# A change to a kernel

A Trainium2 kernel in raw Bass. Each change is traced through the code before it is run; then its result is given, and at the end why.

## The kernel

This version passes the check below. Parts that the changes do not touch are left out, as marked.

~~~python
from contextlib import ExitStack
from itertools import zip_longest
import concourse.bass as bass
from concourse import mybir
from concourse.alu_op_type import AluOpType as ALU
F32 = mybir.dt.float32
BF16 = mybir.dt.bfloat16
I32 = mybir.dt.int32
ACT = mybir.ActivationFunctionType
AX_X = mybir.AxisListType.X
P = 128
DM = 256
T = 256
TC = T // P
FC = DM // P
# ... lines 16 to 21 left out
N_EXP = 64
TOP = 6
CAP = 96
FF = 128
SHARED = 512
BIG = 1e30
LAMBDA_INIT = 0.8 - 0.6
def past(b, n):
    return True if not isinstance(b, int) else b >= n
def opens(a):
    return isinstance(a.n, int) and a.n == 0
def held(eng, count):
    if isinstance(count, int):
        return count
    register = eng.alloc_register()
    eng.reg_mov(register, count)
    return register
# ... lines 39 to 41 left out
        base = (at - lag) % 3
        self.slot = (base + shift) % 3
        self.turn = (self.n - base) // 3 if isinstance(t, int) else None
        self.on = not isinstance(t, int) or 0 <= self.n < n_batches
# ... lines 46 to 48 left out
def run_stage(eng, step, n_batches, lags, shift, begin):
    first = next(f for f in range(lags + 3, lags + 6) if (n_batches - f) % 3 == 0)
    for t in range(begin, first):
        whole(step(lambda lag, t=t: At(t, t, lag, n_batches, shift)))
    with eng.Fori(0, (n_batches - first) // 3) as i:
        for r in range(3):
            def at_lag(lag, r=r):
                a = At(i * 3 + (first + r), first + r, lag, n_batches, shift)
                a.turn = i + (first + r - lag - (first + r - lag) % 3) // 3
                return a
            whole(step(at_lag))
def run_both(eng, self_step, cross_step, n_batches, self_lags, cross_lags):
    shift = n_batches % 3
    run_stage(eng, self_step, n_batches, self_lags, 0, 0)
    for t in range(self_lags):
        ending = self_step(lambda lag, t=n_batches + t: At(t, t, lag, n_batches, 0))
        opening = cross_step(lambda lag, t=t: At(t, t, lag, n_batches, shift))
        for _ in zip_longest(ending, opening):
            pass
# ... lines 68 to 74 stand in the diff
    RM = RK + NP
    SCALE = HD ** -0.5
# ... lines 77 to 79 left out
    N_TOK = n_batches * T
    STACK_LOADS = []
    for is_q in (True, False):
        part_of = [pair[0 if is_q else 1] for pair in PAIRS]
        at = 0
# ... lines 85 to 99 left out
    KEYS = ctxT_in.shape[1]
    E = 2
    D = HD // E
    NGR = 8
# ... lines 104 to 108 left out
    QW, KW = E * T, E * KEYS
# ... lines 110 to 116 stand in the diff
        at = 0
        while at < len(part_of):
            n_run = 1
            while at + n_run < len(part_of) and part_of[at + n_run] == part_of[at] + n_run:
# ... lines 121 to 130 left out
    with ExitStack() as ctx:
        def sb(label, shape, dt=F32):
            return ctx.enter_context(nc.sbuf_tensor(f"att_{label}", shape, dt))
        sems = []
        def sem(label):
            sems.append(nc.alloc_semaphore(f"att_{label}"))
            return sems[-1]
# ... lines 138 to 142 left out
        p_k = ctx.enter_context(nc.psum_tensor("self_p_k", [P, 512], F32))
# ... lines 144 to 150 left out
        o_bias = sb("o_bias", [P, TC, DM])
# ... lines 152 to 158 stand in the diff
        qkb = sb("qkb", [P, 2, 2, T])
# ... lines 160 to 191 left out
        e_bias = sb("cross_e_bias", [P, TC, N_EXP])
        lam_in = sb("cross_lam_in", [P, 4, 8])
        lam_pr = sb("cross_lam_pr", [P, 2, 8])
# ... lines 195 to 206 stand in the diff
        cqk = qk[:, :, :, :].rearrange("p z c n -> p (z c n)")[:, 0:QW + KW]
# ... lines 208 to 224 left out
        x2T = sb("cross_x2T", [P, 3, FC, T])
        gate_e = sb("cross_gate_e", [P, TC, N_EXP])
        gate_1 = sb("cross_gate_1", [P, TC, N_EXP])
        gate = sb("cross_gate", [P, TC, N_EXP])
        gate_b = sb("cross_gate_b", [P, TC, N_EXP + 2])
# ... lines 230 to 251 stand in the diff
        s_pj = sem("projection_in_psum")
# ... lines 253 to 285 left out
        s_y = sem("y_ready")
# ... lines 287 to 293 stand in the diff
        c_x = [sem(f"cross_x_loaded{p}") for p in range(3)]
# ... lines 295 to 318 left out
        c_exp = sem("cross_probs_ready")
# ... lines 320 to 337 left out
        c_lg = sem("cross_logits_in_psum")
# ... lines 339 to 356 stand in the diff
        block = ctx.enter_context(nc.Block())
        @block.sync
        def _(sp):
# ... lines 360 to 374 left out
            def cross_loads():
                loads = [(w_q[:, :, :, :].rearrange("p f c m -> p f (c m)"), CW["q"].rearrange("(f p) m -> p f m", p=P)),
                         (w_k[:, :, :, :].rearrange("p f c m -> p f (c m)"), CW["k"].rearrange("(f p) m -> p f m", p=P)),
                         (cb_proj[:, :], CW["proj_bias"]),
# ... lines 379 to 385 stand in the diff
                for dst, src in loads:
                    sp.dma_start(dst, src).then_inc(c_wts, 16)
                assert len(loads) == C_N_LOADS
            def step(at_lag):
                X, A, B, M, S, O, R = (at_lag(lag) for lag in range(7))
                if X.on:
                    if past(X.n, 3):
                        sp.wait_ge(s_vp, X.n - 2)
                    sp.dma_start(xT[:, X.slot, :, :], xT_rows[X.n]).then_inc(s_x[X.slot], 16)
# ... lines 395 to 400 left out
                if B.on:
# ... lines 402 to 408 left out
                    for is_q, row, src_row, m in STACK_LOADS:
                        stack, src = (q_stack, q_src) if is_q else (k_stack, k_src)
                        sp.dma_start(stack[row:row + m, B.slot, :], src[src_row:src_row + m, :])\
                          .then_inc(s_st[B.slot], 16)
                if R.on:
                    sp.wait_ge(s_yb, R.n + 1)
                    sp.dma_start(res_rows[R.n], y_res[:, R.slot, :, :]).then_inc(s_bst[R.slot], 16)
                    if opens(R):
# ... lines 417 to 424 stand in the diff
                        sp.dma_start(rows[O.n], zeros[:, :, :]).then_inc(s_zero, 16)
# ... lines 426 to 444 left out
            def cross_step(at_lag):
                X, A, B, M, S, R, Q = (at_lag(lag) for lag in (0, 1, 2, 3, 4, 6, 7))
# ... lines 447 to 467 left out
                if B.on:
# ... lines 469 to 475 left out
                    for e in range(E):
                        q_src = cq_dram[B.slot][e].rearrange("t (d h) n -> (t d) (h n)", h=NH)
                        k_src = ck_dram[B.slot][e].rearrange("t (d h) n -> (t d) (h n)", h=NH)
                        for is_q, row, src_row, m in C_STACK_LOADS:
                            stack, src, n = (q_stack, q_src, T) if is_q else (k_stack, k_src, KEYS)
# ... lines 481 to 485 left out
                if R.on:
                    sp.wait_ge(c_r2, R.n + 1)
                    sp.dma_start(yT_out[R.n], x2T[:, R.slot, :, :]).then_inc(c_tst[R.slot], 16)
# ... lines 489 to 493 left out
                                     cnmaxT[k * E * NH:(k + 1) * E * NH, M.slot, :]).then_inc(c_mr[M.slot], 16)
# ... lines 495 to 500 stand in the diff
                    sp.wait_ge(c_wts, 16)
                    sp.wait_ge(c_lo, n_lo)
                    if past(A.n, 3):
                        sp.wait_ge(c_st[A.slot], 16 * C_N_ST * A.turn)
# ... lines 505 to 510 left out
            sp.wait_ge(s_zero, 16 * len(moe) * (n_batches + 1))
# ... lines 512 to 514 left out
            for p in range(3):
# ... lines 516 to 521 stand in the diff
            def scores(S, g):
                if g or past(S.n, 1):
                    pe.wait_ge(s_exp, NG * S.n + g)
                if g == 0:
                    pe.wait_ge(s_mr[S.slot], 16 * NP * (S.turn + 1))
# ... lines 527 to 756 left out
            def cross_step(at_lag):
# ... lines 758 to 764 left out
                if opens(A):
                    pe.wait_ge(c_wts, 16 * C_N_LOADS)
                    pe.wait_ge(c_init, C_N_INIT)
# ... lines 768 to 774 stand in the diff
                        pe.wait_ge(c_v, 2 * (A.n - 1))
# ... lines 776 to 841 left out
                if B.on:
# ... lines 843 to 849 stand in the diff
                    mm.then_inc(c_vp, 1)
# ... lines 851 to 879 left out
                if M.on:
                    n_nmp = held(pe, M.n + 1)
                    pe.wait_ge(c_init, C_N_INIT)
                    pe.wait_ge(c_nmp, n_nmp)
# ... lines 884 to 890 stand in the diff
# ... lines 891 to 913 left out
                if R.on:
# ... lines 915 to 931 stand in the diff
            run_both(pe, step, cross_step, n_batches, LAGS, C_LAGS)
        @block.scalar
        def _(act):
            act.wait_ge(s_wp, 48)
            act.activation(identb[:, :], ident[:, :], ACT.Copy).then_inc(s_init, 1)
            def exp(S, g):
# ... lines 938 to 940 left out
                act.activation(probs[:, g % 4, :], p_sc[:, :, :].rearrange("p b n -> p (b n)"), ACT.Exp,
                               scale=SCALE).then_inc(s_exp, 1)
# ... lines 943 to 1053 left out
            def cross_step(at_lag):
# ... lines 1055 to 1069 left out
                if R.on:
                    act.wait_ge(c_sh, R.n + 1)
                    if past(R.n, 3):
                        act.wait_ge(c_stored[R.slot], 16 * R.turn)
# ... lines 1074 to 1077 left out
                    for c in range(TC):
                        ins = act.activation(y_sb[:, R.slot, c, :], y_sum[:, c, :], ACT.Identity,
                                             bias=shift[:, c:c + 1], scale=crstd[:, c:c + 1])
                    ins.then_inc(c_y, 1)
                if A.on and not shared(A):
                    copy_k(A)
# ... lines 1084 to 1091 stand in the diff
                if R.on:
                    act.wait_ge(c_r2p, R.n + 1)
                    if past(R.n, 3):
                        act.wait_ge(c_lg, R.n - 2)
                        act.wait_ge(c_tst[R.slot], 16 * R.turn)
                    act.activation(x2T[:, R.slot, :, :].rearrange("p f n -> p (f n)"), p_q[:, :], ACT.Copy).then_inc(c_r2, 1)
# ... lines 1098 to 1167 left out
        def _(dve):
# ... lines 1169 to 1290 left out
            def choose(R):
                c = 5 * R.n
                n_biased = held(dve, c + 3)
                dve.wait_ge(c_init, C_N_INIT)
                dve.wait_ge(c_gc, n_biased)
                for tc in range(TC):
                    ins = dve.max(top_v[:, tc, :], gate_b[:, tc, :])
                ins.then_inc(c_gc, 1)
                n_top = held(dve, c + 4)
                dve.wait_ge(c_init, C_N_INIT)
                dve.wait_ge(c_gc, n_top)
                for tc in range(TC):
                    ins = dve.match_replace(without[:, tc, :], top_v[:, tc, :], gate_b[:, tc, :], -BIG)
                ins.then_inc(c_gc, 1)
# ... lines 1305 to 1311 stand in the diff
                dve.wait_ge(c_mask, Q.n + 1)
                dve.tensor_tensor(gate_m[:, :, :], gate[:, :, :], mask[:, :, :], ALU.mult).then_inc(c_gm, 1)
                dve.wait_ge(c_gm, c + 1)
                dve.tensor_reduce(gate_s[:, :], gate_m[:, :, :], AX_X, ALU.add).then_inc(c_gm, 1)
                dve.wait_ge(c_gm, c + 2)
                dve.tensor_scalar(gate_s1[:, :], gate_s[:, :], 1e-20, None, ALU.add).then_inc(c_gm, 1)
# ... lines 1318 to 1320 left out
                if past(Q.n, 3):
                    dve.wait_ge(c_pst[Q.slot], 16 * Q.turn)
                for tc in range(TC):
# ... lines 1324 to 1364 stand in the diff
                if M.on:
# ... lines 1366 to 1374 left out
                if S.on:
# ... lines 1376 to 1392 stand in the diff
                    dve.wait_ge(c_red, NGR * (M.n + 1))
# ... lines 1394 to 1417 left out
                if O.on:
                    dve.wait_ge(c_out, O.n + 1)
                    dve.wait_ge(c_res_in[O.slot], 16 * (O.turn + 1))
# ... lines 1421 to 1424 left out
                    dve.tensor_tensor(y_sum[:, :, :].rearrange("p c n -> p (c n)"), p_q[:, :],
                                      x_res[:, O.slot, :, :].rearrange("p c n -> p (c n)"), ALU.add).then_inc(c_sum, 1)
                yield
                if B.on:
                    cross_reduce(B, 2)
# ... lines 1430 to 1436 stand in the diff
                    for c in range(TC):
                        dve.bn_stats(cstats[:, c, :], y_sum[:, c, :]).then_inc(c_ln, 1)
                    n_stats = held(dve, base + 2)
                    dve.wait_ge(c_init, C_N_INIT)
# ... lines 1441 to 1444 left out
                        dve.bn_aggr(cmv[:, c, :], cstats[:, c, :]).then_inc(c_ln, 1)
# ... lines 1446 to 1452 stand in the diff
            def step(at_lag):
                A, O, R = (at_lag(lag) for lag in (1, 5, 6))
                if opens(O):
                    pool.wait_ge(s_wts, 16 * N_LOADS)
                    pool.wait_ge(s_init, N_INIT)
                if R.on:
                    pool.wait_ge(s_y, R.n + 1)
                    if past(R.n, 3):
                        pool.wait_ge(s_bst[R.slot], 16 * R.turn)
# ... lines 1462 to 1491 left out
                if O.on:
# ... lines 1493 to 1497 left out
                    pool.tensor_scalar(var_eps[:, :], mv[:, :, 1], EPS, None, ALU.add).then_inc(s_ve, 1)
# ... lines 1499 to 1501 left out
                if A.on:
                    pool.wait_ge(s_mid, A.n + 1)
                    pool.tensor_tensor(parts[:, :, 2, :, :].rearrange("p z c n -> p z (c n)"),
# ... lines 1505 to 1569 stand in the diff
                    pool.wait_ge(c_ln, n_mv)
                    if past(O.n, 1):
                        pool.wait_ge(c_y, n_y)
                    pool.tensor_scalar(cvar_eps[:, :], cmv[:, :, 1], EPS, None, ALU.add).then_inc(c_ve, 1)
                    pool.tensor_scalar(neg_mean[:, :], cmv[:, :, 0], -1.0, None, ALU.mult).then_inc(c_ve, 1)
                    n_ve = held(pool, 2 * (O.n + 1))
                    pool.wait_ge(c_init, C_N_INIT)
                    pool.wait_ge(c_ve, n_ve)
# ... lines 1578 to 1599 stand in the diff
    ROW = DM + N_EXP
    SK = SHARED // P
    NF = n_batches // 2
# ... lines 1603 to 1617 stand in the diff
    finish_at = {u: f for f, u in enumerate(FINISH)}
    scale_at = {u + 2: f for f, u in enumerate(FINISH)}
    store_at = {u + 3: f for f, u in enumerate(FINISH)}
    x_rows = x2.rearrange("(b c p) d -> b p c d", p=P, c=TC)
# ... lines 1622 to 1625 left out
    with ExitStack() as ctx:
        def sb(label, shape, dt=F32):
            return ctx.enter_context(nc.sbuf_tensor(f"ffn_{label}", shape, dt))
        def sem(label):
            return outer.enter_context(nc.semaphore(f"ffn_{label}"))
        def bank(label):
            return ctx.enter_context(nc.psum_tensor(f"ffn_{label}", [P, 512], F32))
        ident = sb("ident", [P, P])
# ... lines 1634 to 1639 stand in the diff
        x_sb = sb("x_sb", [P, 3, TC, DM])
        xg = sb("xg", [CAP, NX, EJ, ROW])
# ... lines 1642 to 1648 left out
        both = sb("both_sums", [P, 2, FT, DM])
# ... lines 1650 to 1656 left out
        shift = sb("shift", [P, 3, FT])
# ... lines 1658 to 1665 stand in the diff
        s_g = [sem(f"tokens_gathered{p}") for p in range(NX)]
# ... lines 1667 to 1690 left out
        def _(sp):
            for dst, src in ((ident[:, :], C["ident"]),
# ... lines 1693 to 1700 stand in the diff
                        sp.wait_ge(s_hp, 2 * (t - 2))
                    sp.dma_start(xT[:, t % 3, :, :], x2T[t]).then_inc(s_x[t % 3], 16)
# ... lines 1703 to 1727 left out
        def _(pe):
            pe.wait_ge(s_w, 48)
            for u in range(END):
# ... lines 1731 to 1772 left out
                if u in out_at:
# ... lines 1774 to 1777 left out
                    for j in range(EJ):
# ... lines 1779 to 1784 stand in the diff
                t, second = u // 2, u % 2
                if u in hidden_at:
                    k = hidden_at[u]
# ... lines 1788 to 1809 left out
        def _(dve):
            dve.memset(xg[:, :, :, :], 0.0).then_inc(s_z, 1)
            dve.memset(neg_half[:, :], -0.5).then_inc(s_z, 1)
            for u in range(END):
# ... lines 1814 to 1825 left out
                if not second and 1 <= t <= n_batches:
                    b = t - 1
                    dve.wait_ge(s_yp, b + 1)
                    dve.tensor_tensor(acc[:, b * TC * DM:(b + 1) * TC * DM], p_y[:, :],
                                      x_sb[:, b % 3, :, :].rearrange("p c n -> p (c n)"), ALU.add).then_inc(s_y, 1)
                if u in out_at:
# ... lines 1832 to 1834 left out
                    if k >= 3:
                        for j in range(EJ):
                            dve.wait_ge(s_add[j], 16 * (k - 2))
                    for j in range(EJ):
# ... lines 1839 to 1844 stand in the diff
                    dve.wait_ge(s_y, 2 * (f + 1))
                    if f >= 3:
                        dve.wait_ge(s_o, f - 2)
                    dve.tensor_tensor(r_sb[:, f % 3, :, :].rearrange("p c n -> p (c n)"),
                                      both[:, f % 2, :, :].rearrange("p c n -> p (c n)"),
                                      acc[:, f * FT * DM:(f + 1) * FT * DM], ALU.add).then_inc(s_sum, 1)
# ... lines 1851 to 1853 left out
                    for c in range(FT):
                        ins = dve.bn_stats(stats[:, c, :], r_sb[:, f % 3, c, :])
                    ins.then_inc(s_st, 1)
# ... lines 1857 to 1859 left out
                    for c in range(FT):
                        ins = dve.bn_aggr(mv[:, f % 3, c, :], stats[:, c, :])
                    ins.then_inc(s_mv, 1)
# ... lines 1863 to 1869 stand in the diff
                    out=xg[:, k % NX, j, :], out_offset=None, in_=x2[:, :],
                    in_offset=bass.IndirectOffsetOnAxis(ap=slots[:, e:e + 1], axis=0),
                    bounds_check=n_tok - 1, oob_is_err=False).then_inc(s_g[k % NX], 16)
            def add(k, j):
# ... lines 1874 to 1876 left out
                pool.indirect_dma_start(
                    out=moe[j][:, :], out_offset=bass.IndirectOffsetOnAxis(ap=slots[:, e:e + 1], axis=0),
                    in_=ye[:, k % 3, j, :], in_offset=None, bounds_check=n_tok + CAP - 1, oob_is_err=True,
                    compute_op=ALU.add).then_inc(s_add[j], 16)
            for u in range(END):
                if u in gather_at:
                    k = gather_at[u]
# ... lines 1884 to 1889 stand in the diff
                    k = add_at[u]
                    pool.wait_ge(s_ye, k + 1)
                    add(k, 0)
# ... lines 1893 to 1900 left out
                if u in finish_at:
# ... lines 1902 to 1908 left out
                    pool.tensor_scalar(neg_mean[:, :], mv[:, f % 3, :, 0], -1.0, None, ALU.mult).then_inc(s_ve, 1)
# ... lines 1910 to 1914 left out
def program(nc, A, out):
    x = A["x"]
    n_tok = x.shape[0]
    n_batches = n_tok // T
    W = {k: {n[len(k) + 1:]: a for n, a in A.items() if n.startswith(k + "_")} for k in ("self", "cross", "ffn", "const")}
    x1 = nc.dram_tensor("x1", [n_tok, DM], F32, kind="Internal").ap()
# ... lines 1921 to 1932 stand in the diff
    out = {"x": a["x"].reshape(-1, DM)}
    out["x_by_feature"] = a["x"].transpose(0, 2, 1).reshape(-1, T)
    out["ctx_by_feature"] = a["ctx_1024"].transpose(0, 2, 1).reshape(-1, a["ctx_1024"].shape[1])
# ... lines 1936 to 1955 left out
    freqs = np.power(f32(10000.0), np.arange(0, HD, 2, dtype=f32) / f32(HD)).astype(f32)
    angles = (np.arange(T, dtype=f32)[:, None] * freqs[None]).astype(f32).astype(np.float64)
    out["const_cos"] = np.repeat(np.cos(angles).astype(f32).T, NH, 0)
# ... lines 1959 to 1965 stand in the diff
# ... lines 1966 to 1969 left out
    A = {n[3:]: nc.dram_tensor(n, v.shape, mybir.dt.from_np(v.dtype), kind="ExternalInput").ap()
         for n, v in arrays.items()}
    n_tok = A["x"].shape[0]
# ... lines 1973 to 1976 left out
~~~

## The check

Each version is built for the chip and then run in the instruction-level simulator with its race detector on. The run must end, and the outputs must be finite and agree with the reference within bounds. A version can fail by a data race, a semaphore race, a deadlock, NaN or inf, wrong values, a read of memory that it has not written, or a refusal by the build. The simulator fills memory that was never written with NaN and refuses most reads of bytes that still belong to an earlier tile.

## Change 1, to the kernel above

~~~diff
--- before.py
+++ after.py
@@ -68,7 +68,7 @@
     run_stage(eng, cross_step, n_batches, cross_lags, shift, self_lags)
     for t in range(n_batches, n_batches + cross_lags):
         whole(cross_step(lambda lag, t=t: At(t, t, lag, n_batches, shift)))
-def attention(nc, n_batches, x_in, xT_in, W, ctxT_in, CW, consts, y_out, res_out, z_out, yT_out, table, moe):
+def attention(nc, n_batches, x_in, xT_in, W, ctxT_in, CW, consts, y_out, res_out, z_out, yT_out, counts_out, moe):
     LAGS = 6
     NR = 2
     RK = 6 * HD
@@ -110,7 +110,7 @@
     C_SCALE = D ** -0.5
     EARLY = 3
     C_N_LOADS = 12 + TC
-    C_N_INIT = 9
+    C_N_INIT = 5
     C_STACK_LOADS = []
     for is_q in (True, False):
         part_of = [pair[0 if is_q else 1] for pair in PAIRS]
@@ -152,7 +152,6 @@
         next_bias = sb("next_bias", [P, TC, DM])
         neg_half = sb("neg_half", [P, TC])
         zeros = sb("zeros", [P, TC, DM])
-        spare = sb("spare_rows", [CAP, N_EXP], I32)
         cos_t = sb("cos_t", [P, T])
         sin_t = sb("sin_t", [P, T])
         xT = sb("xT", [P, 3, FC, T])
@@ -195,12 +194,9 @@
         lam_e = sb("cross_lam_e", [P, 2])
         lam_n = sb("cross_lam_n", [P, 1])
         lam_1 = sb("cross_lam_1", [P, 1])
-        earlier_f = sb("cross_earlier_f", [P, P])
-        earlier = sb("cross_earlier", [P, P], BF16)
-        everyone = sb("cross_everyone", [P, P], BF16)
+        until_f = sb("cross_until_f", [P, P])
+        until = sb("cross_until", [P, P], BF16)
         ones = sb("cross_ones", [P, P], BF16)
-        e_number_f = sb("cross_e_number_f", [1, N_EXP])
-        e_number = sb("cross_e_number", [P, N_EXP], BF16)
         cx_sb = xT
         cxT = sb("cross_xT", [P, FC, T])
         ctxT = sb("cross_ctxT", [P, 3, FC, KEYS])
@@ -230,22 +226,16 @@
         top_v = sb("cross_top_v", [P, TC, 8])
         without = sb("cross_without", [P, TC, N_EXP + 2])
         mask = sb("cross_mask", [P, TC, N_EXP], BF16)
-        mask_sum = sb("cross_mask_sum", [P, N_EXP], BF16)
-        key = sb("cross_key", [P, TC, N_EXP])
-        key_8 = sb("cross_key_8", [P, TC, 8])
-        slot_i = sb("cross_slot_i", [P, 3, TC, TOP], I32)
+        counts = sb("cross_counts", [N_EXP, 3, T], BF16)
         gate_m = sb("cross_gate_m", [P, TC, N_EXP])
         gate_s = sb("cross_gate_s", [P, TC])
         gate_s1 = sb("cross_gate_s1", [P, TC])
         gate_r = sb("cross_gate_r", [P, TC])
         prob = sb("cross_prob", [P, 3, TC, N_EXP])
-        tok_f = sb("cross_tok_f", [P, TC])
-        tok_i = sb("cross_tok_i", [P, 3, TC], I32)
         s_wp = sem("projection_weights_loaded")
         s_cs = sem("angles_loaded")
         s_wts = sem("other_weights_loaded")
-        s_sp = sem("spare_rows_ready")
-        s_zero = sem("sums_and_table_cleared")
+        s_zero = sem("sums_cleared")
         s_init = sem("init_done")
         s_x = [sem(f"x_loaded{p}") for p in range(3)]
         s_res_in = [sem(f"residual_loaded{p}") for p in range(3)]
@@ -287,7 +277,6 @@
         s_yb = sem("y_biased")
         s_stored = [sem(f"y_stored{p}") for p in range(3)]
         s_bst = [sem(f"biased_y_stored{p}") for p in range(3)]
-        s_table = sem("table_cleared")
         c_wts = sem("cross_weights_loaded")
         c_init = sem("cross_init_done")
         c_lam = sem("cross_lambda_chain")
@@ -339,18 +328,13 @@
         c_ge = sem("cross_gate_exp_ready")
         c_gc = sem("cross_gate_chain")
         c_mask = sem("cross_mask_ready")
-        c_pos = sem("cross_positions_in_psum")
-        c_key = sem("cross_positions_read")
-        c_k8 = sem("cross_slots_sorted")
+        c_pos = sem("cross_counts_in_psum")
+        c_cnt = sem("cross_counts_ready")
         c_gm = sem("cross_gate_sum_chain")
-        c_msum = sem("cross_mask_summed")
         c_prob = sem("cross_prob_ready")
-        c_slot = sem("cross_slots_ready")
-        c_tok = sem("cross_tokens_ready")
-        c_tk = sem("cross_token_chain")
         c_tst = [sem(f"cross_x2T_stored{p}") for p in range(3)]
         c_pst = [sem(f"cross_prob_stored{p}") for p in range(3)]
-        c_scat = [sem(f"cross_slots_scattered{p}") for p in range(3)]
+        c_cst = [sem(f"cross_counts_stored{p}") for p in range(3)]
         c_ones = sem("cross_k_rows_of_ones")
         def shared(A):
             return isinstance(A.n, int) and A.n < 4
@@ -379,7 +363,7 @@
                          (cw_v[:, :, :], CW["v"].rearrange("(f p) m -> p f m", p=P)),
                          (cw_o[:, :, :], CW["o"].rearrange("(k p) m -> p k m", p=P)),
                          (w_r[:, :, :], CW["r"].rearrange("(f p) e -> p f e", p=P)),
-                         (earlier_f[:, :], consts["earlier"])]
+                         (until_f[:, :], consts["until"])]
                 loads += [(lam_in[:, n, :], CW["lam"][n:n + 1, :].to_broadcast([P, 8])) for n in range(4)]
                 loads += [(e_bias[:, c, :], CW["e_bias"].to_broadcast([P, N_EXP])) for c in range(TC)]
                 loads += [(cv_bias[:, :], CW["v_bias"])]
@@ -417,8 +401,6 @@
                         cross_loads()
                 if O.on:
                     if opens(O):
-                        sp.wait_ge(s_sp, 1)
-                        sp.dma_start(table.rearrange("(c e) o -> c (e o)", e=N_EXP), spare[:, :]).then_inc(s_table, 16)
                         for m in moe:
                             sp.dma_start(m[N_TOK:N_TOK + CAP, :], zeros[0:CAP, 0, :]).then_inc(s_zero, 16)
                     for rows in moe_rows:
@@ -495,6 +477,8 @@
                 if Q.on:
                     sp.wait_ge(c_prob, Q.n + 1)
                     sp.dma_start(cy_rows[Q.n][:, :, DM:DM + N_EXP], prob[:, Q.slot, :, :]).then_inc(c_pst[Q.slot], 16)
+                    sp.wait_ge(c_cnt, Q.n + 1)
+                    sp.dma_start(counts_out[Q.n], counts[:, Q.slot, :]).then_inc(c_cst[Q.slot], 16)
                 yield
                 if A.on:
                     n_lo = held(sp, A.n + 1)
@@ -516,6 +500,7 @@
                 sp.wait_ge(c_stored[p], 16 * len(range((p - n_batches) % 3, n_batches, 3)))
                 sp.wait_ge(c_pst[p], 16 * len(range((p - n_batches) % 3, n_batches, 3)))
                 sp.wait_ge(c_tst[p], 16 * len(range((p - n_batches) % 3, n_batches, 3)))
+                sp.wait_ge(c_cst[p], 16 * len(range((p - n_batches) % 3, n_batches, 3)))
         @block.tensor
         def _(pe):
             pe.wait_ge(s_wp, 48)
@@ -768,7 +753,7 @@
                 if A.on:
                     pe.wait_ge(c_x[A.slot], 16 * (A.turn + 1))
                     if R.on and past(R.n, 1):
-                        pe.wait_ge(c_key, R.n)
+                        pe.wait_ge(c_cnt, R.n)
                     if past(A.n, 3):
                         pe.wait_ge(c_mT, A.n - 2)
                     elif past(A.n, 2):
@@ -843,7 +828,7 @@
                     if A.on:
                         pe.wait_ge(c_qe, 2 * (A.n + 1))
                     elif R.on:
-                        pe.wait_ge(c_key, R.n)
+                        pe.wait_ge(c_cnt, R.n)
                     for f in range(FC):
                         mm = pe.matmul(p_k[0:KEYS, 0:DM], ctxT[:, B.slot, f, :], cw_v[:, f, :],
                                        start=(f == 0), stop=(f == FC - 1))
@@ -884,7 +869,7 @@
                     if B.on:
                         pe.wait_ge(c_v, 2 * (B.n + 1))
                     elif R.on and past(R.n, 1):
-                        pe.wait_ge(c_key, R.n)
+                        pe.wait_ge(c_cnt, R.n)
                     for c in range(TC):
                         mm = pe.transpose(p_k[0:NP * E * NH, c * P // 2:(c + 1) * P // 2].bitcast(BF16),
                                           cnmax_parts[:, c, :, :].rearrange("p t u -> p (t u)"), identb[:, :])
@@ -915,17 +900,11 @@
                     if M.on:
                         pe.wait_ge(c_mT, M.n + 1)
                     elif past(R.n, 1):
-                        pe.wait_ge(c_key, R.n)
+                        pe.wait_ge(c_cnt, R.n)
                     pe.wait_ge(c_mask, R.n + 1)
-                    if past(R.n, 1):
-                        pe.wait_ge(c_msum, 2 * R.n)
-                    for tc in range(TC):
-                        out = p_k[:, tc * N_EXP:(tc + 1) * N_EXP]
-                        pe.matmul(out, earlier[:, :], mask[:, tc, :], start=True, stop=False)
-                        if tc == 1:
-                            pe.matmul(out, everyone[:, :], mask[:, 0, :], start=False, stop=False)
-                        pe.matmul(out, everyone[:, :], mask_sum[:, :], start=False, stop=False)
-                        mm = pe.matmul(out, ones[:, :], e_number[:, :], start=False, stop=True)
+                    pe.matmul(p_k[0:N_EXP, 0:P], mask[:, 0, :], until[:, :], start=True, stop=True)
+                    pe.matmul(p_k[0:N_EXP, P:T], mask[:, 0, :], ones[:, :], start=True, stop=False)
+                    mm = pe.matmul(p_k[0:N_EXP, P:T], mask[:, 1, :], until[:, :], start=False, stop=True)
                     mm.then_inc(c_pos, 1)
                 if S.on:
                     cross_values(S, 7)
@@ -1084,8 +1063,8 @@
                 yield
                 if opens(X):
                     act.wait_ge(c_wts, 16 * C_N_LOADS)
-                    act.activation(earlier[:, :], earlier_f[:, :], ACT.Copy, scale=float(N_EXP)).then_inc(c_init, 1)
-                    act.wait_ge(c_lam, 3)
+                    act.activation(until[:, :], until_f[:, :], ACT.Copy).then_inc(c_init, 1)
+                    act.wait_ge(c_lam, 2)
                     act.activation(lam_e[:, :], lam_e[:, :], ACT.Exp).then_inc(c_lam, 1)
                 if S.on:
                     cross_exp(S, 2)
@@ -1305,7 +1284,6 @@
                 dve.wait_ge(c_gc, c + 5)
                 if past(R.n, 1):
                     dve.wait_ge(c_pos, R.n)
-                    dve.wait_ge(c_msum, 2 * R.n)
                 dve.tensor_scalar(mask[:, :, :], without[:, :, 0:N_EXP], -BIG, None, ALU.is_equal).then_inc(c_mask, 1)
             def weights(Q):
                 c = 4 * Q.n
@@ -1324,41 +1302,25 @@
                     ins = dve.tensor_scalar(prob[:, Q.slot, tc, :], gate_m[:, tc, :], gate_r[:, tc:tc + 1], None,
                                             ALU.mult)
                 ins.then_inc(c_prob, 1)
-            def positions(R):
+            def copy_counts(R):
                 dve.wait_ge(c_pos, R.n + 1)
-                dve.tensor_tensor(key[:, :, :], p_k[:, 0:TC * N_EXP].rearrange("p (c e) -> p c e", c=TC),
-                                  mask[:, :, :], ALU.mult).then_inc(c_key, 1)
-            def sort_slots(Q):
-                n_key = held(dve, Q.n + 1)
-                dve.wait_ge(c_init, C_N_INIT)
-                dve.wait_ge(c_key, n_key)
-                for tc in range(TC):
-                    ins = dve.max(key_8[:, tc, :], key[:, tc, :])
-                ins.then_inc(c_k8, 1)
-                dve.wait_ge(c_k8, Q.n + 1)
-                if past(Q.n, 3):
-                    dve.wait_ge(c_scat[Q.slot], 16 * TC * TOP * Q.turn)
-                dve.tensor_scalar(slot_i[:, Q.slot, :, :], key_8[:, :, 0:TOP], 1.0, None, ALU.subtract)\
-                   .then_inc(c_slot, 1)
+                if past(R.n, 3):
+                    dve.wait_ge(c_cst[R.slot], 16 * R.turn)
+                dve.tensor_copy(counts[:, R.slot, :], p_k[0:N_EXP, 0:T]).then_inc(c_cnt, 1)
             def cross_step(at_lag):
                 X, B, M, S, O, R, Q = (at_lag(lag) for lag in (0, 2, 3, 4, 5, 6, 7))
                 if opens(X):
-                    dve.memset(everyone[:, :], float(N_EXP)).then_inc(c_init, 1)
                     dve.memset(ones[:, :], 1.0).then_inc(c_init, 1)
-                    dve.memset(mask_sum[:, :], 0.0).then_inc(c_init, 1)
                     dve.memset(gate_b[:, :, N_EXP:N_EXP + 2], BIG).then_inc(c_init, 1)
-                    dve.memset(e_number[:, :], 0.0).then_inc(c_lam, 1)
                     dve.wait_ge(c_wts, 16 * C_N_LOADS)
                     dve.tensor_tensor(lam_pr[:, :, :], lam_in[:, 0:4:2, :], lam_in[:, 1:4:2, :], ALU.mult).then_inc(c_lam, 1)
-                    dve.wait_ge(c_lam, 2)
+                    dve.wait_ge(c_lam, 1)
                     dve.tensor_reduce(lam_e[:, :], lam_pr[:, :, :], AX_X, ALU.add).then_inc(c_lam, 1)
                 if B.on and not past(B.n, 3):
                     dve.wait_ge(s_sc, NG * (n_batches - 2 + B.n))
                     dve.memset(k_stack[P // 4:P // 2, B.slot, 0:NH * KEYS + KPAD], 1.0).then_inc(c_ones, 1)
                 if M.on:
                     cross_reduce(M, EARLY)
-                if Q.on:
-                    sort_slots(Q)
                 if O.on:
                     cross_normalise(O, 3)
                 yield
@@ -1376,17 +1338,15 @@
                     cross_normalise(S, 0)
                 yield
                 if opens(X):
+                    dve.wait_ge(c_lam, 3)
+                    dve.tensor_tensor(lam_n[:, :], lam_e[:, 1:2], lam_e[:, 0:1], ALU.subtract).then_inc(c_lam, 1)
                     dve.wait_ge(c_lam, 4)
-                    dve.tensor_tensor(lam_n[:, :], lam_e[:, 1:2], lam_e[:, 0:1], ALU.subtract).then_inc(c_lam, 1)
+                    dve.tensor_scalar(lam_n[:, :], lam_n[:, :], LAMBDA_INIT, None, ALU.subtract).then_inc(c_lam, 1)
                     dve.wait_ge(c_lam, 5)
-                    dve.tensor_scalar(lam_n[:, :], lam_n[:, :], LAMBDA_INIT, None, ALU.subtract).then_inc(c_lam, 1)
+                    dve.tensor_scalar(lam_1[:, :], lam_n[:, :], 1.0, None, ALU.add).then_inc(c_lam, 1)
                     dve.wait_ge(c_lam, 6)
-                    dve.tensor_scalar(lam_1[:, :], lam_n[:, :], 1.0, None, ALU.add).then_inc(c_lam, 1)
-                    dve.wait_ge(c_lam, 7)
                     dve.tensor_scalar(cv_bias[:, :], cv_bias[:, :], lam_1[:, 0:1], None, ALU.mult).then_inc(c_init, 1)
                     dve.tensor_scalar(cw_o[:, :, :], cw_o[:, :, :], 1.0 - LAMBDA_INIT, None, ALU.mult).then_inc(c_init, 1)
-                    dve.wait_ge(c_tk, 1)
-                    dve.tensor_copy(e_number[0:1, :], e_number_f[0:1, :]).then_inc(c_init, 1)
                 if M.on:
                     cross_reduce(M, EARLY + 4)
                     chain = 3 * M.n
@@ -1430,7 +1390,7 @@
                 if S.on:
                     cross_normalise(S, 2)
                 if R.on:
-                    positions(R)
+                    copy_counts(R)
                 if O.on:
                     dve.wait_ge(c_sum, O.n + 1)
                     base = 4 * O.n
@@ -1446,7 +1406,6 @@
             run_both(dve, step, cross_step, n_batches, LAGS, C_LAGS)
         @block.gpsimd
         def _(pool):
-            pool.iota(spare[:, :], pattern=[[0, N_EXP]], base=N_TOK, channel_multiplier=1).then_inc(s_sp, 1)
             pool.wait_ge(s_cs, 32)
             cos2 = cos_t[:, :].unsqueeze(1).to_broadcast([P, 2, T])
             sin2 = sin_t[:, :].unsqueeze(1).to_broadcast([P, 2, T])
@@ -1505,65 +1464,17 @@
                                        qk_rest[:, :, :, :].rearrange("p z c n -> p z (c n)"),
                                        parts[:, :, 1, :, :].rearrange("p z c n -> p z (c n)"), ALU.subtract)\
                         .then_inc(s_lo, 1)
-            def scatter(Q, at):
-                for x in at:
-                    tc, k = x // TOP, x % TOP
-                    pool.indirect_dma_start(
-                        out=table[:, :], out_offset=bass.IndirectOffsetOnAxis(
-                            ap=slot_i[:, Q.slot, tc, k:k + 1], axis=0),
-                        in_=tok_i[:, Q.slot, tc:tc + 1], in_offset=None, bounds_check=N_EXP * CAP - 1,
-                        oob_is_err=False).then_inc(c_scat[Q.slot], 16)
-            def scatter_in_round(Q, S, g, at):
-                if S.on:
-                    n_exp = held(pool, NGR * S.n + g + 1)
-                    pool.wait_ge(c_init, C_N_INIT)
-                    pool.wait_ge(c_exp, n_exp)
-                scatter(Q, at)
             def cross_step(at_lag):
-                X, A, S, O, R, Q = (at_lag(lag) for lag in (0, 1, 4, 5, 6, 7))
-                if opens(X):
-                    pool.iota(e_number_f[:, :], pattern=[[1, N_EXP]], base=1, channel_multiplier=0,
-                              allow_small_or_imprecise_dtypes=True).then_inc(c_tk, 1)
-                    pool.iota(tok_f[:, :], pattern=[[P, TC]], base=-T, channel_multiplier=1,
-                              allow_small_or_imprecise_dtypes=True).then_inc(c_init, 1)
-                if opens(Q):
-                    pool.wait_ge(s_table, 16)
-                    pool.wait_ge(c_init, C_N_INIT)
-                if Q.on:
-                    pool.tensor_scalar(tok_f[:, :], tok_f[:, :], float(T), None, ALU.add).then_inc(c_tk, 1)
-                    n_tk, n_scat = held(pool, Q.n + 2), held(pool, 16 * TC * TOP * Q.turn)
-                    n_now = held(pool, Q.n + 1)
-                    pool.wait_ge(c_init, C_N_INIT)
-                    pool.wait_ge(c_tk, n_tk)
-                    if past(Q.n, 3):
-                        pool.wait_ge(c_scat[Q.slot], n_scat)
-                    pool.tensor_copy(tok_i[:, Q.slot, :], tok_f[:, :]).then_inc(c_tok, 1)
-                    if S.on:
-                        n_exp = held(pool, NGR * S.n + 1)
-                    pool.wait_ge(c_init, C_N_INIT)
-                    pool.wait_ge(c_tok, n_now)
-                    pool.wait_ge(c_slot, n_now)
-                    if S.on:
-                        pool.wait_ge(c_exp, n_exp)
-                    scatter(Q, range(0, 1))
-                    scatter_in_round(Q, S, 1, range(1, 3))
-                yield
+                A, O = (at_lag(lag) for lag in (1, 5))
                 if A.on:
                     pool.wait_ge(c_hi, A.n + 1)
                     if past(A.n, 1):
                         pool.wait_ge(c_lo, A.n)
                     pool.tensor_tensor(cqk_rest[:, :], cqk[:, :], cparts[:, 0, :], ALU.subtract).then_inc(c_rest, 1)
-                if Q.on:
-                    scatter_in_round(Q, S, 2, range(3, 4))
-                    scatter_in_round(Q, S, 3, range(4, 6))
-                    scatter_in_round(Q, S, 4, range(6, 7))
                 yield
                 if A.on:
                     pool.wait_ge(c_mid, A.n + 1)
                     pool.tensor_tensor(cparts[:, 2, :], cqk_rest[:, :], cparts[:, 1, :], ALU.subtract).then_inc(c_lo, 1)
-                if Q.on:
-                    scatter_in_round(Q, S, 5, range(7, 9))
-                    scatter_in_round(Q, S, 6, range(9, 10))
                 if O.on:
                     n_mv, n_y = held(pool, 4 * (O.n + 1)), held(pool, O.n)
                     pool.wait_ge(c_init, C_N_INIT)
@@ -1578,22 +1489,11 @@
                     pool.tensor_tensor(crstd[:, :], cvar_eps[:, :], neg_half[:, :], ALU.pow).then_inc(c_rs, 1)
                     pool.wait_ge(c_rs, O.n + 1)
                     pool.tensor_tensor(shift[:, :], neg_mean[:, :], crstd[:, :], ALU.mult).then_inc(c_sh, 1)
-                if R.on:
-                    pool.wait_ge(c_mask, R.n + 1)
-                    pool.wait_ge(c_pos, R.n + 1)
-                    for tc in range(TC):
-                        if tc:
-                            pool.wait_ge(c_msum, 2 * R.n + tc)
-                        pool.tensor_tensor(mask_sum[:, :], mask_sum[:, :], mask[:, tc, :], ALU.add).then_inc(c_msum, 1)
-                if Q.on:
-                    scatter_in_round(Q, S, 7, range(10, 12))
             run_both(pool, step, cross_step, n_batches, LAGS, C_LAGS)
-            for p in range(3):
-                pool.wait_ge(c_scat[p], 16 * TC * TOP * len(range((p - n_batches) % 3, n_batches, 3)))
     nc.all_engine_barrier()
     nc.clear_and_free_semaphores(sems)
     nc.all_engine_barrier()
-def feed_forward(nc, outer, n_batches, W, C, x2, x2T, table, moe, out):
+def feed_forward(nc, outer, n_batches, W, C, x2, x2T, counts, moe, out):
     n_tok = n_batches * T
     EJ = 2
     N_PAIRS = N_EXP // EJ
@@ -1603,15 +1503,21 @@
     FT = 2 * TC
     NX = 6
     NW = 4
-    GATHER = [k * 9 // 8 for k in range(N_PAIRS)]
+    GROUPS = P // n_batches
+    OF_GROUP = N_EXP // GROUPS
+    N_COUNTS = GROUPS + 2
+    PREFIX, META = 1, 3
+    GATHER = [k * 9 // 8 + 4 for k in range(N_PAIRS)]
+    SLOTS = [max(META, k + 1) for k in range(N_PAIRS)]
     LAST_Y = 2 * n_batches
-    FINISH = [LAST_Y + 1 - (NF - 1 - f) * 4 // 3 for f in range(NF)]
+    FINISH = [LAST_Y + 1 - (NF - 1 - f) * 5 // 4 for f in range(NF)]
     END = LAST_Y + 6
     gather_at = {u: k for k, u in enumerate(GATHER)}
-    turn_at = {u + 4: k for k, u in enumerate(GATHER)}
-    hidden_at = {u + 5: k for k, u in enumerate(GATHER)}
-    out_at = {u + 6: k for k, u in enumerate(GATHER)}
-    add_at = {u + 7: k for k, u in enumerate(GATHER)}
+    slots_at = {u: [k for k in range(N_PAIRS) if SLOTS[k] == u] for u in set(SLOTS)}
+    turn_at = {u + 3: k for k, u in enumerate(GATHER)}
+    hidden_at = {u + 4: k for k, u in enumerate(GATHER)}
+    out_at = {u + 5: k for k, u in enumerate(GATHER)}
+    add_at = {u + 6: k for k, u in enumerate(GATHER)}
     weights_at = {u + 1: k for k, u in enumerate(GATHER)}
     rows_at = {u - 3: f for f, u in enumerate(FINISH)}
     both_at = {u - 1: f for f, u in enumerate(FINISH)}
@@ -1634,6 +1540,21 @@
         sw1 = sb("sw1", [P, FC, SHARED])
         sw2 = sb("sw2", [P, SK, DM])
         slots = sb("slots", [CAP, N_EXP], I32)
+        steps = sb("steps", [P, CAP + 4])
+        blocks = sb("blocks", [P, P])
+        count = sb("counts", [P, OF_GROUP, T], BF16)
+        own_n = sb("own_counts", [P, OF_GROUP])
+        first = sb("first_slots", [P, OF_GROUP])
+        beyond = sb("slots_beyond", [P, OF_GROUP])
+        from_first = sb("from_first", [P, OF_GROUP, CAP], BF16)
+        from_beyond = sb("from_beyond", [P, OF_GROUP, CAP], BF16)
+        in_batch = sb("in_batch", [P, OF_GROUP, CAP], BF16)
+        facts = sb("batch_facts", [P, OF_GROUP, 3], BF16)
+        left = sb("slots_left", [CAP, N_EXP])
+        none = sb("no_token", [CAP, N_EXP])
+        base = sb("first_tokens", [CAP, N_EXP])
+        at_most = sb("at_most", [CAP, 2 * EJ, T], BF16)
+        slots_f = sb("slots_f", [CAP, N_EXP])
         acc = sb("x_plus_shared", [P, n_batches * TC * DM])
         w1 = sb("w1", [P, NW, EJ, FC, FF])
         w2 = sb("w2", [P, NW, EJ, DM])
@@ -1658,8 +1579,16 @@
         neg_half = sb("neg_half", [P, FT])
         p_xg, p_he, p_y, p_ye = (bank(f"p{n}") for n in range(4))
         p_h = ctx.enter_context(nc.psum_tensor("ffn_ph", [P, 2, 512], F32))
+        p_cnt = ctx.enter_context(nc.psum_tensor("ffn_pcnt", [P, 2, 512], F32))
         s_w = sem("weights_loaded")
-        s_tb = sem("table_loaded")
+        s_cl = sem("counts_loaded")
+        s_cc = sem("first_slot_chain")
+        s_pre = sem("first_slots_in_psum")
+        s_meta = sem("batches_of_slots_in_psum")
+        s_bc = sem("first_token_chain")
+        s_cp = sem("counts_of_slots_in_psum")
+        s_sf = sem("slots_counted")
+        s_sl = sem("slots_ready")
         s_z = sem("rows_cleared")
         s_x = [sem(f"x_loaded{p}") for p in range(3)]
         s_we = [sem(f"expert_weights_loaded{p}") for p in range(NW)]
@@ -1693,8 +1622,13 @@
                              (sw1[:, :, :], W["sw1"].rearrange("(f p) m -> p f m", p=P)),
                              (sw2[:, :, :], W["sw2"].rearrange("(k p) m -> p k m", p=P))):
                 sp.dma_start(dst, src).then_inc(s_w, 16)
-            sp.dma_start(slots[:, :], table.rearrange("(c e) o -> c (e o)", e=N_EXP)).then_inc(s_tb, 16)
             for u in range(-4, END):
+                if u == -3:
+                    sp.dma_start(steps[:, :], C["steps"]).then_inc(s_cl, 16)
+                    sp.dma_start(blocks[:, :], C["blocks"]).then_inc(s_cl, 16)
+                    for g in range(GROUPS):
+                        sp.dma_start(count[g * n_batches:(g + 1) * n_batches, :, :],
+                                     counts[:, g * OF_GROUP:(g + 1) * OF_GROUP, :]).then_inc(s_cl, 16)
                 if u % 2 == 0 and 0 <= u // 2 + 2 < n_batches:
                     t = u // 2 + 2
                     if t >= 3:
@@ -1779,6 +1713,30 @@
                         mm = pe.matmul(p_ye[0:CAP, j * DM:(j + 1) * DM], heT[:, k % 2, j, :], w2[:, k % NW, j, :],
                                        start=True, stop=True)
                     mm.then_inc(s_yep, 1)
+                if u == PREFIX:
+                    pe.wait_ge(s_cl, 16 * N_COUNTS)
+                    pe.wait_ge(s_cc, 1)
+                    pe.matmul(p_ye[:, 0:OF_GROUP], blocks[:, :], own_n[:, :], start=True, stop=True).then_inc(s_pre, 1)
+                if u == META:
+                    pe.wait_ge(s_cc, 9)
+                    for g in range(GROUPS):
+                        if g:
+                            pe.wait_ge(s_meta, g)
+                        of = slice(g * n_batches, (g + 1) * n_batches)
+                        for j in range(OF_GROUP):
+                            at = 64 + 3 * (g * OF_GROUP + j)
+                            mm = pe.matmul(p_ye[0:CAP, at:at + 3], in_batch[of, j, :], facts[of, j, :],
+                                           start=True, stop=True)
+                        mm.then_inc(s_meta, 1)
+                for k in slots_at.get(u, ()):
+                    if k >= 2:
+                        pe.wait_ge(s_sf, k - 1)
+                    for j in range(EJ):
+                        e = k * EJ + j
+                        g, x = e // OF_GROUP * n_batches, e % OF_GROUP
+                        mm = pe.matmul(p_cnt[0:CAP, k % 2, j * T:(j + 1) * T], in_batch[g:g + n_batches, x, :],
+                                       count[g:g + n_batches, x, :], start=True, stop=True)
+                    mm.then_inc(s_cp, 1)
         @block.scalar
         def _(act):
             for u in range(END):
@@ -1839,6 +1797,45 @@
                         ins = dve.tensor_scalar(ye[:, k % 3, j, :], p_ye[0:CAP, j * DM:(j + 1) * DM],
                                                 wcol[:, k % NX, j:j + 1], None, ALU.mult)
                     ins.then_inc(s_ye, 1)
+                if u == PREFIX:
+                    dve.wait_ge(s_cl, 16 * N_COUNTS)
+                    dve.tensor_copy(own_n[:, :], count[:, :, T - 1]).then_inc(s_cc, 1)
+                    dve.memset(facts[:, :, 2], 1.0).then_inc(s_cc, 1)
+                    dve.tensor_copy(facts[:, :, 1], steps[:, CAP:CAP + 1].to_broadcast([P, OF_GROUP])).then_inc(s_cc, 1)
+                    dve.wait_ge(s_pre, 1)
+                    dve.tensor_copy(first[:, :], p_ye[:, 0:OF_GROUP]).then_inc(s_cc, 1)
+                    dve.wait_ge(s_cc, 4)
+                    dve.tensor_tensor(beyond[:, :], first[:, :], own_n[:, :], ALU.add).then_inc(s_cc, 1)
+                    dve.tensor_copy(facts[:, :, 0], first[:, :]).then_inc(s_cc, 1)
+                    number = steps[:, 0:CAP].unsqueeze(1).to_broadcast([P, OF_GROUP, CAP])
+                    dve.tensor_tensor(from_first[:, :, :], number, first[:, :].unsqueeze(2).to_broadcast(
+                        [P, OF_GROUP, CAP]), ALU.is_ge).then_inc(s_cc, 1)
+                    dve.wait_ge(s_cc, 5)
+                    dve.tensor_tensor(from_beyond[:, :, :], number, beyond[:, :].unsqueeze(2).to_broadcast(
+                        [P, OF_GROUP, CAP]), ALU.is_ge).then_inc(s_cc, 1)
+                    dve.wait_ge(s_cc, 8)
+                    dve.tensor_tensor(in_batch[:, :, :], from_first[:, :, :], from_beyond[:, :, :], ALU.subtract)\
+                       .then_inc(s_cc, 1)
+                if u == META:
+                    fact = p_ye[0:CAP, 64:64 + 3 * N_EXP].rearrange("p (e m) -> p e m", m=3)
+                    dve.wait_ge(s_meta, GROUPS)
+                    dve.tensor_scalar(left[:, :], fact[:, :, 0], -1.0, steps[0:CAP, CAP + 1:CAP + 2], ALU.mult, ALU.add)\
+                       .then_inc(s_bc, 1)
+                    dve.tensor_scalar(none[:, :], fact[:, :, 2], steps[0:CAP, CAP + 3:CAP + 4],
+                                      steps[0:CAP, CAP + 2:CAP + 3], ALU.mult, ALU.add).then_inc(s_bc, 1)
+                    dve.wait_ge(s_bc, 2)
+                    dve.tensor_tensor(base[:, :], none[:, :], fact[:, :, 1], ALU.add).then_inc(s_bc, 1)
+                    dve.wait_ge(s_bc, 3)
+                for k in slots_at.get(u, ()):
+                    dve.wait_ge(s_cp, k + 1)
+                    for j in range(EJ):
+                        e = k * EJ + j
+                        ins = dve.tensor_scalar(at_most[:, e % (2 * EJ), :], p_cnt[0:CAP, k % 2, j * T:(j + 1) * T],
+                                                left[:, e:e + 1], base[:, e:e + 1], ALU.is_le, ALU.add,
+                                                accum_out=slots_f[:, e:e + 1])
+                    ins.then_inc(s_sf, 1)
+                    dve.wait_ge(s_sf, k + 1)
+                    dve.tensor_copy(slots[:, k * EJ:(k + 1) * EJ], slots_f[:, k * EJ:(k + 1) * EJ]).then_inc(s_sl, 1)
                 if u in finish_at:
                     f = finish_at[u]
                     dve.wait_ge(s_both, f + 1)
@@ -1863,7 +1860,6 @@
         @block.gpsimd
         def _(pool):
             pool.wait_ge(s_z, 2)
-            pool.wait_ge(s_tb, 16)
             def gather(k, j):
                 e = k * EJ + j
                 pool.indirect_dma_start(
@@ -1884,6 +1880,7 @@
                     if k >= NX:
                         pool.wait_ge(s_gp, k - NX + 1)
                         pool.wait_ge(s_wc, k - NX + 1)
+                    pool.wait_ge(s_sl, k + 1)
                     gather(k, 0)
                     gather(k, 1)
                 if u in add_at:
@@ -1921,12 +1918,12 @@
     x1_res = nc.dram_tensor("x1_with_bias", [n_tok, DM], F32, kind="Internal").ap()
     x2 = nc.dram_tensor("x2_and_gates", [n_tok, DM + N_EXP], F32, kind="Internal").ap()
     x2T = nc.dram_tensor("x2_by_feature", [n_batches, P, FC, T], F32, kind="Internal").ap()
-    table = nc.dram_tensor("slot_table", [N_EXP * CAP, 1], I32, kind="Internal").ap()
+    counts = nc.dram_tensor("token_counts", [n_batches, N_EXP, T], BF16, kind="Internal").ap()
     moe = [nc.dram_tensor(f"expert_sums{j}", [n_tok + CAP, DM], F32, kind="Internal").ap() for j in range(2)]
     with ExitStack() as outer:
         attention(nc, n_batches, x, A["x_by_feature"], W["self"], A["ctx_by_feature"], W["cross"], W["const"],
-                  x1, x1_res, x2, x2T, table, moe)
-        feed_forward(nc, outer, n_batches, W["ffn"], W["const"], x2, x2T, table, moe, out)
+                  x1, x1_res, x2, x2T, counts, moe)
+        feed_forward(nc, outer, n_batches, W["ffn"], W["const"], x2, x2T, counts, moe, out)
 def laid_out(inputs):
     import numpy as np
     a = {n: np.asarray(v) for n, v in inputs.items()}
@@ -1959,7 +1956,12 @@
     out["const_sin"] = np.repeat(np.sin(angles).astype(f32).T, NH, 0)
     out["const_ident"] = np.eye(P, dtype=f32)
     at = np.arange(P)
-    out["const_earlier"] = (at[:, None] < at[None]).astype(f32)
+    out["const_until"] = (at[:, None] <= at[None]).astype(f32)
+    nb = a["x"].shape[0]
+    out["const_blocks"] = ((at[:, None] // nb == at[None] // nb) & (at[:, None] < at[None])).astype(f32)
+    n_tok = out["x"].shape[0]
+    out["const_steps"] = np.concatenate([np.broadcast_to(np.arange(CAP, dtype=f32), (P, CAP)),
+                                         np.stack([T * (at % nb), at, n_tok - T + at, T - n_tok - at], 1)], 1).astype(f32)
     return {n: np.ascontiguousarray(v) for n, v in out.items()}
 def kernel(**inputs):
     import numpy as np
~~~

### Trace

1. Hunks in order.
- Signature: `table` becomes `counts_out`; `C_N_INIT` 9 to 5.
- SBUF: `spare`, `earlier*`, `everyone`, `e_number*`, `mask_sum`, `key*`, `slot_i`, `tok_*` go; `until_f`, `until`, `counts` [64,3,256] bf16 come.
- Semaphores: `s_sp`, `s_table`, `c_key`, `c_k8`, `c_msum`, `c_slot`, `c_tok`, `c_tk`, `c_scat` go; `c_cnt`, `c_cst` come.
- Sync: loads `until_f`, stores `counts`, final wait on `c_cst`.
- Tensor: `c_key` waits become `c_cnt`; three matmuls into `p_k[0:64, 0:256]`.
- Scalar, vector: `until` copy, `c_lam` chain renumbered, `copy_counts`.
- Pool: iotas, scatters and `mask_sum` removed.
- `feed_forward`: new schedule, slot-computing tiles, PSUM `p_cnt`, eight semaphores; new matmuls into `p_ye` and `p_cnt`; vector chain writes `slots`; pool waits on `s_sl`.
- Host: `counts` in DRAM, `until`, `blocks`, `steps`.

2. Does `c_init` reach 5? Increments: `until` (scalar), `ones`, `gate_b`, `cv_bias`, `cw_o` (vector): 5. Removed: `everyone`, `mask_sum`, `e_number` copy, `tok_f` iota: 9 − 4 = 5. `c_lam`: product 1, reduce 2, exp waits 2 and gives 3, then waits 3, 4, 5, 6 each follow the previous increment. The load count is unchanged.

3. `p_k` group. The first matmul writes columns 0:128 and ends its group. The second has `start=True` on columns 128:256. The Trainium skill, "PSUM — Partial Sum Buffer", says such a start clears written-bits over the bank but not data, so columns 0:128 survive. The third accumulates on bits the second set. `copy_counts` waits `c_pos` ≥ R.n+1 and, from batch 3, `c_cst[slot]` ≥ 16·turn. Counts are at most 256, exact in bf16. `mask` reuse is guarded by `dve.wait_ge(c_pos, R.n)`. The store waits `c_cnt` ≥ Q.n+1. `c_cnt` is incremented where `c_key` was, by the reader of `p_k`.

4. Removed pool waits. `c_exp`, `c_mask`, `c_pos`, `c_scat` guarded only scatters and `mask_sum`. The DRAM `counts` is complete through the `c_cst` waits and the barrier.

5. Sizes. The batch count is not printed. `END = 2·n_batches + 6` must exceed the old last `add_at`, 34 + 7 = 41, and `acc` takes n_batches × 2 KiB. `GROUPS = P // n_batches` suggests 32: GROUPS 4, OF_GROUP 16, END 70. With 32, operand slices start at partitions 0, 32, 64, 96, the row-tile positions. PSUM: four banks plus 2 plus 2 is 8, exactly full. New SBUF per partition: `count` 8 KiB, three [16,96] bf16 tiles 9 KiB, `at_most` 2 KiB, the rest about 2.2 KiB. The total cannot be formed from the printed lines.

6. `s_cc` chain. Increments: `own_n` 1, memset 2, `facts[:,:,1]` 3, `first` 4, `beyond` 5, `facts[:,:,0]` 6, `from_first` 7, `from_beyond` 8, `in_batch` 9. All come from the vector queue. `beyond` waits 4, `from_beyond` waits 5, `in_batch` waits 8, and the META matmuls wait 9. The prefix matmul waits `s_cl` ≥ 96 (2 + 4 loads) and `s_cc` ≥ 1. META writes `p_ye` columns 64:256 after 9, hence after the read of `first`. `pe.wait_ge(s_meta, g)` separates the four row tiles in that bank.

7. Schedule. SLOTS: k = 0, 1, 2 at u = 3, then k at u = k+1. GATHER(0) = 4, out_at(0) = 9. At u = 3 the tensor engine issues k = 0, 1, then waits `s_sf` ≥ 1 for k = 2. The vector engine supplies that at u = 3 after `s_meta` ≥ 4, so no cycle forms there. Bank k%2 reuse: `s_sf` ≥ k−1 means pair k−2 has been read. k and k+1 use different banks, and both experts of a pair share one row group since 16 is even. The expert matmul into `p_ye` at u = 9 follows the wait `s_sf` ≥ 6 at u = 8, which lies behind the `fact` reads and `dve.wait_ge(s_bc, 3)`. Pool's `s_sl` ≥ k+1 precedes the gathers, and `add(k)` comes later on that queue.

8. Other shifts. `weights_at` is gather+1 and `hidden_at` gather+4, previously +5. Last add: GATHER(31) = 38, add at 44. FINISH with NF = 16: f = 0 gives 65 − 75//4 = 47, `both_at` 46, after 44. Finishing f waits `s_y` ≥ 2(f+1), long since produced. Some of the waits on `xg`, `w1` and `both` at these points are left out.

9. `at_most` reuse. Slot e%4 is rewritten every second pair; `dve.wait_ge(s_sf, k + 1)` after each pair orders the writes.

10. Values. `first` is the sum of totals over earlier batches in the group; `in_batch[b, j, c]` is 1 when first ≤ c < beyond. `facts[:,:,0]` is bf16: exact up to 256, and any `first` selected by a slot is below 96. T·b up to 7936 = 31·256 is exact. `left` = c − first. The count of tokens with inclusive count ≤ `left` is the index of the (left+1)-th chosen token. For an occupied slot `none` = (T − n_tok − c) + (n_tok − T + c) = 0, so `base` = T·b and the slot is T·b + count. For an empty slot the matmul gives counts of 0 and `left` = c, so all 256 compare true. Then `base` = n_tok − T + c, and base + 256 = n_tok + c, the spare row of the removed iota (`base=N_TOK, channel_multiplier=1`).

11. Is `base` added once or per element? The line is `tensor_scalar(at_most, p_cnt, left, base, ALU.is_le, ALU.add, accum_out=slots_f)`. The constants of step 10 fit only if `base` enters once, as the seed of an add reduction. If it entered per element, an empty slot would give about 256·n_tok and `add` with `oob_is_err=True` would leave its bounds; occupied slots would pick wrong rows. The Trainium skill does not say which holds. The printed lines are consistent under the once-only reading. Both pointer scalars are fp32, there is one PSUM tensor input, and all operands start at partition 0.

12. Legality and first reads. Matmul pairs share dtype: bf16 with bf16, `blocks` and `own_n` both fp32. GpSimd touches no PSUM. All three `facts` columns, every `count` partition (4 × 32) and each `slots` column are written before being read. The META outputs span three fp32 columns from 64 + 3e, ending at 256, inside the bank.

13. Weighing. No printed line gives a certain fault. Open risks, in the order met: SBUF space or the partition-96 matmul operands at build, then the accumulate semantics of step 11, then unseen waits in the shifted schedule. The riskiest new access is the tensor write to `p_cnt` bank k%2 against the vector read of pair k−2, closed by `pe.wait_ge(s_sf, k - 1)`. The forecast is a pass.

Verdict before the run: it passes the check (chance of passing: 57 in 100).

### Result

The version passed the check. It also gave the right result on a Trainium2 chip.

## Why change 1 passed

A near version failed with a data race:

~~~text
PsumBankConflict: PSUM bank conflict (core 0): PE WRITE(ffn_p3) and the earlier PE WRITE(ffn_p3) both use PSUM bank 3, partitions 0-31, and nothing orders them: the earlier instruction is PE instruction #9801 and engine PE is only synchronized with PE instructions through #9769. PSUM collision: two Tensor Engine matmuls from different row tiles (stationary operands at SBUF partitions 0 and 32, tiling mode 32x128) write the same PSUM bank quadrant (partitions 0-95 and 0-95) without ordering. The PE array runs different row tiles of one tiling mode concurrently; on trn2 this is NRT error 1004 (PSUM_COLLISION) at 4 or more fp32 columns per matmul and silently wrong sums at 1-2 columns.
[cut]
~~~

From that version to this one (the hunks that bear on the fault; 2 others are left out):

~~~diff
--- before.py
+++ after.py
@@ -1720,9 +1720,13 @@
                 if u == META:
                     pe.wait_ge(s_cc, 9)
-                    for e in range(N_EXP):
-                        g, j = e // OF_GROUP * n_batches, e % OF_GROUP
-                        mm = pe.matmul(p_ye[0:CAP, 64 + 3 * e:67 + 3 * e], in_batch[g:g + n_batches, j, :],
-                                       facts[g:g + n_batches, j, :], start=True, stop=True)
-                    mm.then_inc(s_meta, 1)
+                    for g in range(GROUPS):
+                        if g:
+                            pe.wait_ge(s_meta, g)
+                        of = slice(g * n_batches, (g + 1) * n_batches)
+                        for j in range(OF_GROUP):
+                            at = 64 + 3 * (g * OF_GROUP + j)
+                            mm = pe.matmul(p_ye[0:CAP, at:at + 3], in_batch[of, j, :], facts[of, j, :],
+                                           start=True, stop=True)
+                        mm.then_inc(s_meta, 1)
                 for k in slots_at.get(u, ()):
                     if k >= 2:
@@ -1815,5 +1819,5 @@
                 if u == META:
                     fact = p_ye[0:CAP, 64:64 + 3 * N_EXP].rearrange("p (e m) -> p e m", m=3)
-                    dve.wait_ge(s_meta, 1)
+                    dve.wait_ge(s_meta, GROUPS)
                     dve.tensor_scalar(left[:, :], fact[:, :, 0], -1.0, steps[0:CAP, CAP + 1:CAP + 2], ALU.mult, ALU.add)\
                        .then_inc(s_bc, 1)
~~~

The weak point is the META block. Its 64 matmuls all write `p_ye`, the fourth `bank(f"p{n}")` and so `ffn_p3`, on partitions `0:CAP` (0-95). Their stationary operand `in_batch[of, j, :]` starts at partition 0, 32, 64 or 96, so they come from four row tiles.

The deciding rule is stated both in the message and in the Trainium skill, "PSUM — Partial Sum Buffer": different row tiles of one tiling mode must not write one bank quadrant without ordering. That page guards by bank and quadrant, not by address, so disjoint columns do not help, and it leaves the ordering to software. Both give error 1004 at 4 or more columns and wrong sums at 1-2. These writes have 3 columns, which neither covers; no chip run of that case is shown.

The near version issued all 64 in one loop, `for e in range(N_EXP)`, with a single `then_inc(s_meta, 1)`. The message names operands at partitions 0 and 32, likely a matmul of group 0 and e = 16, the first of group 1.

This version increments `s_meta` on the last matmul of each group of 16, and `pe.wait_ge(s_meta, g)` holds the next row tile until that group completes. `dve.wait_ge(s_meta, GROUPS)` raises the reader's wait from 1 to 4 to match. `p_cnt` changes row tile too; there `pe.wait_ge(s_sf, k - 1)` orders reuse of a bank.

The trace in hindsight. Step 6 decided it by closing the row-tile hazard with `pe.wait_ge(s_meta, g)`; step 13 ranked `p_cnt` as riskiest instead.

Step 8 is false in "long since produced": for f = 15 at u = 65 the wait is `s_y` ≥ 32, incremented at u = 64, one step earlier. Step 4 is inexact on `c_scat`: in the removed pool code its wait in the step guarded the rewrite of `tok_i` by `pool.tensor_copy`, not a scatter or `mask_sum`; `tok_i` is gone too, so the conclusion stands.

Step 5 inferred 32 batches; the message's partitions 0 and 32 and tiling 32x128 support it. Step 8 rested on left-out waits, step 11 on unstated accumulate semantics.

The build settles SBUF space and the partition-96 operands. Right values in the simulator and on the chip support `base` entering once.

To carry over. When added matmuls of one tiling mode take stationary operands from different 32-partition starts and write one PSUM bank on the same partitions, check for a wait on a completion increment or an explicit drain between row tiles, even on disjoint columns. Then check that the reader waits for the new total count.
